# A change to a kernel

A Trainium2 kernel in raw Bass. Each change is traced through the code before it is run; then its result is given, and at the end why.

## The inputs

From the reference program:

~~~python
kernel_name = 'mk_gnn_preln_d1_gnn_r16_673c24'
~~~

The reference program's inputs, by name, type and shape:

~~~text
x: float32 [1024, 512]
src: int32 [16384]
dst: int32 [16384]
L0_gnn_cond: float32 [16, 256, 512]
L0_gnn_bn_w: float32 [512]
L0_gnn_bn_b: float32 [512]
L0_gnn_gcn_in_w: float32 [512, 512]
L0_gnn_gcn_in_b: float32 [512]
L0_gnn_gcn_out_w: float32 [512, 512]
L0_gnn_gcn_out_b: float32 [512]
L0_gnn_Wq: float32 [4, 512, 512]
L0_gnn_Wk: float32 [4, 512, 512]
L0_gnn_Wv: float32 [4, 512, 512]
L0_gnn_Wo: float32 [4, 512, 512]
L0_gnn_ln2_w: float32 [4, 512]
L0_gnn_ln2_b: float32 [4, 512]
L0_gnn_ln3_w: float32 [4, 512]
L0_gnn_ln3_b: float32 [4, 512]
L0_gnn_geglu_w: float32 [4, 512, 4096]
L0_gnn_geglu_b: float32 [4, 4096]
L0_gnn_ffo_w: float32 [4, 2048, 512]
L0_gnn_ffo_b: float32 [4, 512]
~~~

## The kernel

This version passes the check below. Parts that the changes do not touch are left out, as marked.

~~~python
import concourse.bass as bass
from concourse import mybir
from contextlib import ExitStack
def gnn_preln_kernel(
    nc: bass.Bass,
    x: bass.AP,
    src: bass.AP,
    dst: bass.AP,
    condT: bass.AP,
    pieces: bass.AP,
    cols: bass.AP,
    rows: bass.AP,
    out: bass.AP,
):
# ... lines 15 to 22 left out
    P = 128
    N, D = x.shape
    NT, KC = N // P, D // P
    GROUPS = condT.shape[0]
    M = condT.shape[3] // 2
    PAIRS = 4
    E = src.shape[0] * src.shape[1]
    CHUNKS = E // P
    HALF = N // 2
    L = (pieces.shape[0] - 10) // 32
    UNITS = GROUPS * PAIRS
    MG = 8
# ... lines 35 to 44 left out
    COL = {"bn_w": 0, "bn_b": 4, "ln2_w": 8, "ln2_b": 24, "ln3_w": 40, "ln3_b": 56, "geglu_b": 72}
    EPS = 1e-5
# ... lines 47 to 49 left out
    RING = 8
# ... lines 51 to 55 left out
    Q_SCALE = 0.125
# ... lines 57 to 61 left out
    with ExitStack() as ctx:
        def sb(name, shape, dt, where=ctx):
            return where.enter_context(nc.sbuf_tensor(name, shape, dt))
        def sem(name):
            return ctx.enter_context(nc.semaphore(name))
        stage = sb("stage", [P, 2, 1024], f32)
        o_full = sb("o_full", [P, PAIRS, P], f32)
        full = sb("full", [P, 2, D], f32)
        bias_row = sb("bias_row", [P, D], f32)
        cols_sb = sb("cols_sb", [P, cols.shape[1]], f32)
        ident = sb("ident", [P, P], f32)
        mhalf = sb("mhalf", [P, NT], f32)
# ... lines 74 to 83 left out
        x_stats = sb("x_stats", [P, NT, 6], f32)
        x_mv = sb("x_mv", [P, NT, 2], f32)
        x_veps = sb("x_veps", [P, NT], f32)
# ... lines 87 to 98 left out
        def overlay(*uses):
            made = []
            for use in uses:
                with ExitStack() as where:
                    made.append([sb(*one, where) for one in use])
            big = max(sum(size(one) for one in use) for use in uses)
            ctx.enter_context(nc.sbuf_tensor(f"room_of_{uses[0][0][0]}", [P, big], mybir.dt.int8))
            return made
        def size(one):
            n = 2 if one[2] in (f16, i16) else 4
# ... lines 109 to 116 stand in the diff
            [("oh_s", [P, RING, P], f16), ("oh_d", [P, RING, HALF], f16), ("iota0", [P, SLOTS + 1], f16),
             ("iota1", [P, HALF], f16), ("shift", [P, HALF], f16), ("minus", [P, P], f16),
# ... lines 119 to 121 left out
        (w_hi,), (_, dig_h, xs_a) = overlay(
            [("w_hi", [P, 4, KC, D], f32r)],
            [("over_wq_hi", [P, KC, D], f32), ("dig_h", [P, NT, HALF], f32), ("xs_a", [P, NT // 2, D], f32)])
        (w_lo,), (_, dig_l, xs_b) = overlay(
            [("w_lo", [P, 4, KC, D], f32r)],
            [("over_wq_lo", [P, KC, D], f32), ("dig_l", [P, NT, HALF], f32), ("xs_b", [P, NT // 2, D], f32)])
# ... lines 128 to 132 left out
        (at_lo,), (counts,), (z1, x1), (v_hi, v_lo), (wg_hi, wg_lo), (hs_lo, pick1, lo_c1, xs_c1) = overlay(
            [("at_lo", [P, NT, N], f32r)],
            [("counts", [P, NT, N], f32)],
            [("z1", [P, NT, D], f32), ("x1", [P, NT, D], f32)],
            [("v_hi", [P, 2, 4, D], f32r), ("v_lo", [P, 2, 4, D], f32r)],
# ... lines 138 to 155 stand in the diff
            [("z3", [P, NT, D], f32)],
# ... lines 157 to 196 left out
        def z_end(t):
# ... lines 198 to 204 stand in the diff
            return both_of(f, t)[:, 0:HALF]
        def high_of(f, t):
            return both_of(f, t)[:, HALF:N]
        def xs_of(t):
            return (xs_a, xs_b)[t // (NT // 2)][:, t % (NT // 2), :]
        ps = ctx.enter_context(nc.psum_tensor("ps", [P, 8, 512], f32))
        sums = ps[:, :, :].rearrange("p a n -> p (a n)")
        K_BANK, V_BANK, S_BANK, T_BANK, PV_BANK, X_BANK, Y_BANK = 0, 1, 2, 3, 4, 6, 7
# ... lines 213 to 233 left out
            sem("heavy_ok"), sem("order_mm"), sem("seat_ok"), sem("pick_ok"), sem("pick_mm"), sem("picked"))
# ... lines 235 to 242 stand in the diff
        c_hi, c_lo = sem("c_hi"), sem("c_lo")
# ... lines 244 to 247 left out
        g_mm, xs_ok, xs_hi_ok, xs_lo_ok, agg_mm, gcn_ok = (
            sem("g_mm"), sem("xs_ok"), sem("xs_hi_ok"), sem("xs_lo_ok"), sem("agg_mm"), sem("gcn_ok"))
# ... lines 250 to 252 left out
        s_mm, mx_ok, exp_ok, rinv_ok, pn_ok = (sem("s_mm"), sem("mx_ok"), sem("exp_ok"), sem("rinv_ok"),
                                               sem("pn_ok"))
# ... lines 255 to 261 stand in the diff
                                                      sem("h_att"), sem("z3_ok"), sem("h_bias"))
        t3_mm, full3_ok, x3_hi_ok, x3_ok = sem("t3_mm"), sem("full3_ok"), sem("x3_hi_ok"), sem("x3_ok")
        u_mm, gel_ok, ff_ok, f_hi_ok, f_ok, ffo_mm, h_ffo = (
            sem("u_mm"), sem("gel_ok"), sem("ff_ok"), sem("f_hi_ok"), sem("f_ok"), sem("ffo_mm"),
            sem("h_ffo"))
# ... lines 267 to 271 left out
        def wait_apart(eng, on, value):
            eng.wait_ge(on, value)
            eng.sem_inc(waited, 1)
        def bits(ap):
            return ap.bitcast(f32)
# ... lines 277 to 312 left out
            return t_sum(n, tiles).rearrange("p t (k n) -> p t k n", n=P)
# ... lines 314 to 319 stand in the diff
            sp.dma_start(ends_i[:, 1, :], dst).then_inc(ends_in, 16)
            for half in range(2):
                r = slice(half * NT // 2, (half + 1) * NT // 2)
                sp.dma_start(x1[:, r, :], x.rearrange("(t p) d -> p t d", p=P)[:, r, :]).then_inc(x_in[half], 16)
            sp.dma_start(cols_sb[:, :], cols).then_inc(cols_in, 16)
# ... lines 325 to 418 left out
        def _(pool):
# ... lines 420 to 440 left out
            def rsqrt(k):
                wait_apart(pool, ln, 2 * k + 2)
                pool.tensor_scalar(veps[:, :], mv[:, 1:2], EPS, None, ALU.add).then_inc(rs, 1)
                pool.wait_ge(rs, 2 * k + 1)
                pool.tensor_tensor(rstd[:, :], veps[:, :], mhalf[:, 0:1], ALU.pow).then_inc(rs, 1)
# ... lines 446 to 466 left out
            pool.tensor_scalar(x_veps[:, 0:KC], x_mv[:, 0:KC, 1], EPS, None, ALU.add).then_inc(b_rs, 1)
            pool.wait_ge(b_rs, 1)
            pool.tensor_tensor(x_veps[:, KC:2 * KC], x_veps[:, 0:KC], mhalf[:, 0:KC], ALU.pow).then_inc(b_rs, 1)
            pool.wait_ge(deg_ok, 1)
            pool.tensor_tensor(dinv[:, :], deg[:, :], mhalf[:, :], ALU.pow).then_inc(dinv_ok, 1)
# ... lines 472 to 494 stand in the diff
                    for ks in (slice(0, 2), slice(2, KC)):
                        last = pool.tensor_tensor(xT3_lo[t // 4][:, ks, r],
                                                  z3[:, t, :].rearrange("p (k n) -> p k n", n=P)[:, ks, :],
# ... lines 498 to 510 left out
                def set_low(q, c):
# ... lines 512 to 520 left out
                    if full_set:
                        pool.tensor_tensor(lo[:, A21, :], stage[:, r % 2, 0:256], bits(hi[:, A21, :]),
                                           ALU.subtract).then_inc(w_ok, 1)
                    else:
                        pool.tensor_tensor(lo[:, 3:7, :], sums_s[:, :, :], bits(hi[:, 3:7, :]),
# ... lines 526 to 533 stand in the diff
                f_low(0, 0, 0, 0)
# ... lines 535 to 554 left out
                ahead_low(5)
# ... lines 556 to 562 stand in the diff
            def w_high(n, slot, place):
                wait_apart(act, stage_in[slot], 8 * n + (16 if slot == 0 else 8))
                act.activation(place, stage[:, slot, :], ACT.Copy).then_inc(w_hi_ok, 1)
            def cond_high(n, slot, part, raw):
                act.activation(cond_hi[slot][:, 2 * part:2 * part + 2, :].rearrange("p k n -> p (k n)"), raw[:, part, :],
                               ACT.Copy).then_inc(c_hi, 1)
# ... lines 569 to 591 left out
            def z1_of(t):
                act.wait_ge(x_rs, 4)
                act.activation(z1[:, t, :], x1[:, t, :], ACT.Identity, scale=x_rstd[:, t:t + 1],
                               bias=x_nm[:, t:t + 1]).then_inc(x0_ok, 1)
# ... lines 596 to 675 left out
            def code_weigh(j):
                place = ring_of(j)[0][:, j % RING, :]
# ... lines 678 to 700 left out
            act.wait_ge(at_out, 32)
# ... lines 702 to 708 stand in the diff
                    act.wait_ge(v_mm, u + 1)
                    act.activation(v_hi[:, slot, mc, :], ps[:, bank, :], ACT.Copy).then_inc(v_hi_ok, 1)
# ... lines 711 to 730 stand in the diff
                    act.activation(oT_hi[:, :, :], o_full[:, :, :], ACT.Copy).then_inc(o_hi_ok, 1)
                def x3_high(t):
                    wait_apart(act, t3_mm, NT * l + t + 1)
                    for k in range(KC):
                        last = act.activation(z3[:, t, k * P:(k + 1) * P],
                                              ps[:, T3_BANK[t], k * P:(k + 1) * P], ACT.Identity,
                                              scale=cols_sb[:, bass.ds(COL["ln3_w"] + KC * l + k, 1)],
                                              bias=cols_sb[:, bass.ds(COL["ln3_b"] + KC * l + k, 1)])
# ... lines 739 to 743 left out
                def piece_high(r, place):
                    wait_apart(act, stage_in[r % 2], 16 * (FIRST_PIECES // 2 + LOADS * l + loads(r)))
# ... lines 746 to 752 stand in the diff
                    act.wait_ge(mx_ok, u + 1)
                    for b in range(2):
                        e = act.activation(pe_[:, b, :], ps[:, S_BANK, b * M:(b + 1) * M], ACT.Exp,
                                           bias=nmx[:, b:b + 1], accum_out=rsum[:, b:b + 1])
                    e.then_inc(exp_ok, 1)
                    if not (first or last and p == 3):
                        k_high(u + 1)
                    if opens_last:
                        x3_high(0)
                    if p == 2 and last:
                        x3_high(3)
# ... lines 764 to 770 stand in the diff
                        v_high(u + 3, (p + 3) % 4, par if p == 0 else 1 - par)
                    if opens_last:
                        x3_high(1)
                    if p == 1 and last:
                        up_high(1)
                    act.wait_ge(t_mm, u + 1)
                    act.activation(pT[:, :, 0, :], ps[:, T_BANK, :].rearrange("p (c n) -> p c n", n=P),
                                   ACT.Copy)\
# ... lines 779 to 788 stand in the diff
                        x3_high(5)
# ... lines 790 to 818 stand in the diff
                def gate_bias(q, c):
                    return cols_sb[:, bass.ds(COL["geglu_b"] + 32 * l + 16 + 2 * q + c, 1)]
                def gelu(s):
                    wait_apart(act, u_mm, 6 * l + s + 1)
                    act.activation(gel[:, s % 2, :], ps[:, step_bank(0, 0, s, 1), :], ACT.Gelu,
                                   bias=gate_bias(0, s % 2)).then_inc(gel_ok, 1)
# ... lines 825 to 945 left out
        def _(dve):
            dve.sem_inc(o_part_ok, 2)
            dve.sem_inc(h_att, 1)
            def norm_stats(k, parts):
                for n, part in enumerate(parts):
                    st = dve.bn_stats(stats[:, n, :], part)
                st.then_inc(ln, 1)
                wait_apart(dve, ln, 2 * k + 1)
                dve.bn_aggr(mv[:, :], stats[:, 0:len(parts), :].rearrange("p a s -> p (a s)"))\
                    .then_inc(ln, 1)
# ... lines 956 to 1208 left out
            def gcn_out(use, t):
                if use:
                    dve.wait_ge(g_mm, NT + t + 1)
                    dve.wait_ge(x1_ok, NT + t + 1)
                    dve.scalar_tensor_tensor(h[:, t, :], ps[:, t, :], dinv[:, t:t + 1], z_end(t),
                                             ALU.mult, ALU.add).then_inc(res_ok, 1)
                else:
                    dve.wait_ge(agg_mm, t + 1)
                    dve.scalar_tensor_tensor(h[:, t, :], ps[:, t, :], dinv[:, t:t + 1], bias_row[:, :],
                                             ALU.mult, ALU.add).then_inc(gcn_ok, 1)
# ... lines 1219 to 1241 left out
            def z2_of(g, k, place=z2):
                norm_wait(k)
                dve.tensor_scalar(place[:, :], h[:, g, :], mv[:, 0:1], rstd[:, 0:1],
                                  ALU.subtract, ALU.mult).then_inc(z2_ok, 1)
# ... lines 1246 to 1265 stand in the diff
                                      ALU.subtract).then_inc(v_ok, 1)
                def k_low(u):
# ... lines 1268 to 1287 stand in the diff
                    dve.wait_ge(pv_mm, u + 1)
# ... lines 1289 to 1302 left out
                def softmax(u):
# ... lines 1304 to 1306 left out
                    for b in range(2):
# ... lines 1308 to 1326 stand in the diff
                        v_low(u + 3, (p + 3) % 4, par if p == 0 else 1 - par)
                    if p == 0 and not first:
                        o_low(g - 1)
# ... lines 1330 to 1347 stand in the diff
                    if p == 2 and last:
                        x3_low(2)
                        x3_low(3)
                def residual(g, k):
                    dve.wait_ge(wo_mm, GROUPS * l + g + 1)
                    dve.tensor_tensor(h[:, g, :], h[:, g, :], ps[:, Y_BANK, :], ALU.add).then_inc(h_att, 1)
                    wait_apart(dve, h_att, GROUPS * l + g + 2)
                    norm_stats(k, [h[:, g, :]])
                def z3_of(g, k):
                    norm_wait(k)
                    dve.tensor_scalar(z3[:, g, :], h[:, g, :], mv[:, 0:1], rstd[:, 0:1],
                                      ALU.subtract, ALU.mult).then_inc(z3_ok, 1)
                    if not (isinstance(g, int) and g >= NT - 2):
                        add_bias(g)
                def add_bias(g):
                    dve.wait_ge(z3_ok, GROUPS * l + g + 1)
                    dve.tensor_tensor(h[:, g, :], h[:, g, :], bias_row[:, :], ALU.add).then_inc(h_bias, 1)
                def up_low(r):
                    n = FIRST_PIECES + PIECES * l + r
# ... lines 1367 to 1377 stand in the diff
                    wait_apart(dve, x3_ok, 2 + NT * l + t)
                    dve.tensor_tensor(xT3_lo[t // 4][:, :, r], z3[:, t, :].rearrange("p (k n) -> p k n", n=P),
                                      bits(xT3_hi[t // 4][:, :, r]), ALU.subtract).then_inc(x3_ok, 1)
                def body(g, par, last=False, ahead=True):
                    u, gg = UNITS * l + PAIRS * g, GROUPS * l + g
                    for p in range(1, 4):
                        unit(u + p, gg, p, par, last, t=g)
                    if ahead:
                        cond_low(GROUPS * l + g + 2, par, 0, stage)
                    if not last:
                        unit(u + 4, gg + 1, 0, 1 - par, t=g + 1)
                        if ahead:
                            cond_low(GROUPS * l + g + 2, par, 1, stage)
                    else:
# ... lines 1392 to 1414 stand in the diff
                    return cols_sb[:, bass.ds(COL["geglu_b"] + 32 * l + 2 * q + c, 1)]
                def mlp_step(s):
# ... lines 1417 to 1419 left out
                    dve.scalar_tensor_tensor(ff[:, s % 2, :], ps[:, step_bank(0, 0, s, 0), :], value_bias(0, s % 2),
                                             gel[:, s % 2, :], ALU.add, ALU.mult).then_inc(ff_ok, 1)
# ... lines 1422 to 1478 left out
                def full_set(e):
# ... lines 1480 to 1483 left out
                    dve.scalar_tensor_tensor(ff[:, e, :], ps[:, (z, x)[e], :], value_bias(1, 0), gel[:, e, :],
                                             ALU.add, ALU.mult).then_inc(ff_ok, 1)
                def add_down(q, tiles):
                    for t in tiles:
# ... lines 1488 to 1502 stand in the diff
                x3_low(NT - 1)
# ... lines 1504 to 1517 left out
                for q in range(1, MG):
# ... lines 1519 to 1530 left out
                            cond_low(GROUPS * l + GROUPS, 0, part, stage)
# ... lines 1532 to 1538 stand in the diff
            def product(bank, steps, first=True, last=True):
                n = len(steps)
                for i, (l_hi, l_lo, r_hi, r_lo) in enumerate(steps):
                    pe.matmul(bank, l_hi, r_hi, start=(first and i == 0), stop=False)
                    pe.matmul(bank, l_hi, r_lo, start=False, stop=False)
                    end = pe.matmul(bank, l_lo, r_hi, start=False, stop=(last and i == n - 1))
                return end
# ... lines 1546 to 1713 left out
            with pe.Fori(0, L) as l:
# ... lines 1715 to 1743 left out
                def pv_product(u, p, slot):
                    pe.wait_ge(pT_ok, u + 1)
                    pe.wait_ge(o_part_ok, u + 1)
                    for b in range(2):
# ... lines 1748 to 1755 left out
                        last = pe.matmul(both, v_hi[:, slot, 2 * b + 1, r],
# ... lines 1757 to 1778 stand in the diff
                                               for p in range(PAIRS)]).then_inc(wo_mm, 1)
# ... lines 1780 to 1825 left out
                def set_product(q, c):
# ... lines 1827 to 1851 left out
# ... lines 1852 to 1866 stand in the diff
                        mlp_product(0, 0, 0, 0, slice(0, 2 * P))
# ... lines 1868 to 1877 left out
                    if p == 3 and last:
                        pe.wait_ge(full3_ok, NT * l + 4)
                        mlp_product(0, 0, 0, 1, slice(0, 2 * P))
# ... lines 1881 to 1890 stand in the diff
                    if p == 2 and last:
                        t3(4)
                    if p == 3 and last:
# ... lines 1894 to 1928 stand in the diff
                    if q < MG - 1:
                        pe.wait_ge(ff_ok, 32 * l + 4 * q + 6)
                    for t in range(NT):
                        if q == MG - 1 and t < 4:
                            pe.wait_ge(h_ffo, 64 * l + 8 * q - 3 + t)
# ... lines 1934 to 2017 left out
    D = a["x"].shape[1]
    P, L = 128, a["Wq"].shape[0]
# ... lines 2020 to 2051 left out
~~~

## The check

Each version is built for the chip and then run in the instruction-level simulator with its race detector on. The run must end, and the outputs must be finite and agree with the reference within bounds. A version can fail by a data race, a semaphore race, a deadlock, NaN or inf, wrong values, a read of memory that it has not written, or a refusal by the build. The simulator fills memory that was never written with NaN and refuses most reads of bytes that still belong to an earlier tile.

## Change 1, to the kernel above

~~~diff
--- before.py
+++ after.py
@@ -109,8 +109,9 @@
             for d in one[1][1:]:
                 n *= d
             return n
-        (oT_hi, oT_lo), (sums_s,) = overlay(
+        (oT_hi, oT_lo), (z2_b, z2_c), (sums_s,) = overlay(
             [("oT_hi", [P, PAIRS, P], f32r), ("oT_lo", [P, PAIRS, P], f32r)],
+            [("z2_b", [P, D], f32), ("z2_c", [P, D], f32)],
             [("sums_s", [P, 4, 256], f32)])
         (h,), (oh_s, oh_d, iota0, iota1, shift, minus, before, ones16, ind, ge, per_col, need_row), (_, raw0) = overlay(
             [("h", [P, NT, D], f32)],
@@ -138,18 +139,18 @@
             [("wg_hi", [P, 2, KC, 2, 256], f32r), ("wg_lo", [P, 2, KC, 2, 256], f32r)],
             [("hs_lo", [P, NT, D], f32r), ("pick1", [P, NT, PICKS], f32r), ("lo_c1", [P, N], f32r),
              ("xs_c1", [P, D], f32r)])
-        (x0T,), (oh_s2, oh_d2), (at16,), (kT_hi, kT_lo, pT), (wf_hi, wf_lo) = overlay(
+        (x0T,), (oh_s2, oh_d2), (at16,), (kT_hi, kT_lo, pT, xT2_hi), (wf_hi, wf_lo) = overlay(
             [("x0T", [P, KC, N], f32)],
             [("oh_s2", [P, RING, P], f16), ("oh_d2", [P, RING, HALF], f16)],
             [("at16", [P, NT, N], i16)],
             [("kT_hi", [P, 2 * M], f32r), ("kT_lo", [P, 2 * M], f32r),
-             ("pT", [P, 4, 2, P], f32r)],
+             ("pT", [P, 4, 2, P], f32r), ("xT2_hi", [P, KC, HALF], f32r)],
             [("wf_hi", [P, 2, 2, D], f32r), ("wf_lo", [P, 2, 2, D], f32r)])
-        (d_low, d_high), (xs_hi,), (pe_, pn, q_sb, z2, xT2_hi, xT2_lo), (f0_hi, f0_lo) = overlay(
+        (d_low, d_high), (xs_hi,), (pe_, pn, z2, xT2_lo), (f0_hi, f0_lo) = overlay(
             [("d_low", [P, CHUNKS, 32], f16), ("d_high", [P, 32, CHUNKS], f16)],
             [("xs_hi", [P, NT, D], f32r)],
-            [("p_exp", [P, 2, M], f32), ("p_norm", [P, 2, M], f32), ("q_sb", [P, D], f32),
-             ("z2", [P, D], f32), ("xT2_hi", [P, KC, P], f32r), ("xT2_lo", [P, KC, P], f32r)],
+            [("p_exp", [P, 2, M], f32), ("p_norm", [P, 2, M], f32), ("z2", [P, D], f32),
+             ("xT2_lo", [P, KC, HALF], f32r)],
             [("f0_hi", [P, 2, N], f32r), ("f0_lo", [P, 2, N], f32r)])
         (xs_lo,), (z3,), (f1_hi, f1_lo) = overlay(
             [("xs_lo", [P, NT, D], f32r)],
@@ -198,7 +199,8 @@
             if t < 4:
                 return stage[:, t // 2, t % 2 * D:(t % 2 + 1) * D]
             return (gel, ff)[t // 6][:, t % 2, :]
-        z2_first = o_full[:, :, :].rearrange("p a n -> p (a n)")
+        def flat(ap):
+            return ap.rearrange("p a n -> p (a n)")
         def both_of(f, t):
             return (counts if f == 0 else dig_h)[:, t, 0:HALF].bitcast(i16)
         def low_of(f, t):
@@ -235,8 +237,8 @@
         code_ok, square_ok = sem("code_ok"), sem("square_ok")
         ge_ok, ge_mm, bank_ok, srt_ok = sem("ge_ok"), sem("ge_mm"), sem("bank_ok"), sem("srt_ok")
         d_apart_ok, steps_ok, stairs_ok, d_low_ok, d_oh_ok, b_ln, b_rs = sem("d_apart_ok"), sem("steps_ok"), sem("stairs_ok"), sem("d_low_ok"), sem("d_oh_ok"), sem("b_ln"), sem("b_rs")
-        ln = sem("ln")
-        rs = sem("rs")
+        ln, first_ln = sem("ln"), sem("first_ln")
+        rs, first_rs = sem("rs"), sem("first_rs")
         x_ln, x_rs, x1_ok, x_end_ok = sem("x_ln"), sem("x_rs"), sem("x1_ok"), sem("x_end_ok")
         x0_ok, x0_far, res_ok, x0_mm, x0T_ok = sem("x0_ok"), sem("x0_far"), sem("res_ok"), sem("x0_mm"), sem("x0T_ok")
         bn_ok, bnf_ok, y_far, y_hi, y_lo = sem("bn_ok"), sem("y_far"), sem("bnf_ok"), sem("y_hi"), sem("y_lo")
@@ -255,7 +257,7 @@
         t_mm, pT_hi_ok, pT_ok, pv_mm = sem("t_mm"), sem("pT_hi_ok"), sem("pT_ok"), sem("pv_mm")
         z2_ok, t2_mm, full2_ok, x2_hi_ok, x2_ok = (sem("z2_ok"), sem("t2_mm"), sem("full2_ok"),
                                                    sem("x2_hi_ok"), sem("x2_ok"))
-        q_mm, q_ok, qt_mm, qb_hi_ok, qb_ok, qb_zero = (sem("q_mm"), sem("q_ok"), sem("qt_mm"),
+        q_mm, q_ok, qb_hi_ok, qb_ok, qb_zero = (sem("q_mm"), sem("q_ok"),
                                                        sem("qb_hi_ok"), sem("qb_ok"), sem("qb_zero"))
         o_part_ok = sem("o_part_ok")
         o_hi_ok, o_ok, wo_mm, h_att, z3_ok, h_bias = (sem("o_hi_ok"), sem("o_ok"), sem("wo_mm"),
@@ -314,6 +316,18 @@
         T_TILES = (slice(0, 3), slice(3, 4))
         pre = full[:, 0, :]
         pre_5 = full[:, 1, :]
+        FIRST = 4
+        z2_first = [flat(o_full[:, :, :]), z2_b[:, :], z2_c[:, :], full[:, 1, :]]
+        first_stats, first_mv = x_stats[:, 0:FIRST, :], x_mv[:, 0:FIRST, :]
+        first_veps, first_rstd = x_veps[:, 0:FIRST], x_veps[:, FIRST:2 * FIRST]
+        FIRST_BANK = (X_BANK, Y_BANK, PV_BANK, PV_BANK + 1)
+        NORMS = GROUPS + GROUPS - FIRST
+        def ln2_index(t):
+            return max(0, 2 * t - 1)
+        def ln3_index(t):
+            return 2 * t + 2 if t < 2 else t + 4
+        def q_of(t):
+            return z3[:, FIRST + t % FIRST, :]
         @block.sync
         def _(sp):
             sp.dma_start(ends_i[:, 0, :], src).then_inc(ends_in, 16)
@@ -472,23 +486,36 @@
             def zero_q():
                 pool.memset(bits(qbd_hi[:, :, :, :]), 0.0).then_inc(qb_zero, 1)
                 pool.memset(bits(qbd_lo[:, :, :, :]), 0.0).then_inc(qb_zero, 1)
-            rsqrt(0)
+            def first_rsqrt(use):
+                wait_apart(pool, first_ln, 2 * FIRST * (use + 1))
+                pool.tensor_scalar(first_veps, first_mv[:, :, 1], EPS, None, ALU.add).then_inc(first_rs, 1)
+                wait_apart(pool, first_rs, 2 * use + 1)
+                pool.tensor_tensor(first_rstd, first_veps, mhalf[:, 0:FIRST], ALU.pow).then_inc(first_rs, 1)
             pool.wait_ge(agg_mm, NT)
             pool.wait_ge(low_out, 32)
             zero_q()
+            first_rsqrt(0)
             with pool.Fori(0, L) as l:
-                norm0 = 2 * NT * l
-                def x2_low(g):
-                    pool.wait_ge(x2_hi_ok, GROUPS * l + g + 1)
-                    pool.tensor_tensor(xT2_lo[:, :, :].rearrange("p k n -> p (k n)"), full[:, 0, :],
-                                       bits(xT2_hi[:, :, :].rearrange("p k n -> p (k n)")),
-                                       ALU.subtract).then_inc(x2_ok, 1)
-                rsqrt(norm0 + 1)
-                x2_low(1)
-                with pool.Fori(1, GROUPS - 1) as g:
-                    rsqrt(norm0 + 2 * g)
-                    rsqrt(norm0 + 2 * g + 1)
-                    x2_low(g + 1)
+                norm0 = NORMS * l
+                def first_x2_low(k):
+                    pool.wait_ge(full2_ok, 2 * FIRST * l + k + 1)
+                    pool.wait_ge(x2_hi_ok, 2 * FIRST * l + k + 1)
+                    pool.tensor_tensor(xT2_lo[:, k, :], z3[:, k, :], bits(xT2_hi[:, k, :]), ALU.subtract)\
+                        .then_inc(x2_ok, 1)
+                def x2_low(t):
+                    r = slice(t * P, (t + 1) * P)
+                    pool.wait_ge(x2_hi_ok, 2 * FIRST * l + FIRST + t + 1)
+                    pool.tensor_tensor(xT2_lo[:, :, r], full[:, 0, :].rearrange("p (k n) -> p k n", n=P),
+                                       bits(xT2_hi[:, :, r]), ALU.subtract).then_inc(x2_ok, 1)
+                for k in range(2):
+                    first_x2_low(k)
+                for t in range(GROUPS - 1):
+                    if t < FIRST:
+                        rsqrt(norm0 + ln2_index(t))
+                    if t:
+                        rsqrt(norm0 + ln3_index(t - 1))
+                    if t < FIRST:
+                        x2_low(t)
                 def x3_low(t):
                     r = slice(t % 4 * P, (t % 4 + 1) * P)
                     pool.wait_ge(x3_hi_ok, NT * l + t + 1)
@@ -526,8 +553,8 @@
                                            ALU.subtract).then_inc(w_ok, 1)
                 x3_low(0)
                 x3_low(1)
-                rsqrt(norm0 + 2 * NT - 2)
-                rsqrt(norm0 + 2 * NT - 1)
+                rsqrt(norm0 + ln3_index(NT - 2))
+                rsqrt(norm0 + ln3_index(NT - 1))
                 wait_apart(pool, x3_ok, 2 + NT * l + NT)
                 down_low(0)
                 set_low(1, 0)
@@ -556,7 +583,7 @@
                 wait_apart(pool, f_ok, 2 + 32 * l + 32)
                 zero_q()
                 ahead_low(6)
-                rsqrt(norm0 + 2 * NT)
+                first_rsqrt(l + 1)
                 ahead_low(7)
         @block.scalar
         def _(act):
@@ -702,7 +729,7 @@
             for part in range(2):
                 cond_high(0, 0, part, raw0)
             act.wait_ge(agg_mm, NT)
-            with act.Fori(0, L) as l:
+            for l in range(L):
                 def raw_here(n):
                     wait_apart(act, raw_in, 16 * GROUPS * l + 16 * n + 16)
                 def v_high(u, mc, slot, bank=V_BANK):
@@ -711,20 +738,30 @@
                 def k_high(u):
                     act.wait_ge(k_mm, u + 1)
                     act.activation(kT_hi[:, :], ps[:, K_BANK, :], ACT.Copy).then_inc(k_hi_ok, 1)
-                def x2_high(g):
-                    act.wait_ge(full2_ok, g + 1)
-                    act.activation(xT2_hi[:, :, :].rearrange("p k n -> p (k n)"), full[:, 0, :], ACT.Copy)\
-                        .then_inc(x2_hi_ok, 1)
-                def q_copy(g):
-                    act.wait_ge(q_mm, g + 1)
-                    act.activation(q_sb[:, :], ps[:, Y_BANK, :], ACT.Copy, scale=Q_SCALE).then_inc(q_ok, 1)
-                def q_high(g):
-                    act.wait_ge(qt_mm, g + 1)
+                def first_x2_high(k):
+                    wait_apart(act, t2_mm, 2 * FIRST * l + k + 1)
+                    act.activation(xT2_hi[:, k, :], ps[:, FIRST_BANK[k], :], ACT.Identity,
+                                   scale=cols_sb[:, bass.ds(COL["ln2_w"] + KC * l + k, 1)],
+                                   bias=cols_sb[:, bass.ds(COL["ln2_b"] + KC * l + k, 1)]).then_inc(x2_hi_ok, 1)
+                def x2_high(t):
+                    act.wait_ge(full2_ok, 2 * FIRST * l + FIRST + t + 1)
+                    act.activation(xT2_hi[:, :, t * P:(t + 1) * P], full[:, 0, :].rearrange("p (k n) -> p k n", n=P),
+                                   ACT.Copy).then_inc(x2_hi_ok, 1)
+                def q_copy(use, p):
+                    bank = (X_BANK, Y_BANK)[p % 2] if use else FIRST_BANK[p]
+                    act.wait_ge(q_mm, 2 * FIRST * l + FIRST * use + p + 1)
+                    act.activation(z3[:, FIRST:2 * FIRST, p * P:(p + 1) * P],
+                                   ps[:, bank, :].rearrange("d (t n) -> d t n", n=P), ACT.Copy, scale=Q_SCALE)\
+                        .then_inc(q_ok, 1)
+                def q_high(t):
+                    act.wait_ge(q_ok, 2 * FIRST * l + FIRST * (t // FIRST) + FIRST)
+                    if t:
+                        act.wait_ge(s_mm, UNITS * l + PAIRS * t)
                     for e in range(2):
                         r = slice(64 * e, 64 * e + 64)
                         last = act.activation(
                             qbd_hi[r, :, :, r],
-                            ps[r, X_BANK, :].rearrange("d (p b n) -> d p b n", p=PAIRS, b=2), ACT.Copy)
+                            q_of(t)[r, :].rearrange("d (p b n) -> d p b n", p=PAIRS, b=2), ACT.Copy)
                     last.then_inc(qb_hi_ok, 1)
                 def o_high(g):
                     act.wait_ge(o_part_ok, 2 + PAIRS * g + PAIRS)
@@ -746,7 +783,7 @@
                     act.activation(place, stage[:, r % 2, :], ACT.Copy).then_inc(w_hi_ok, 1)
                 def up_high(r):
                     piece_high(r, up_place(0, 0, r))
-                def unit(u, g, p, par, last=False, first=False, opens_last=False):
+                def unit(u, g, p, par, t, last=False, first=False, opens_last=False):
                     if first:
                         act.wait_ge(s_mm, u + 1)
                         k_high(u + 1)
@@ -764,7 +801,7 @@
                     if p == 3 and last:
                         x3_high(4)
                     if p == 3 and not last:
-                        q_high(g + 1)
+                        q_high(t + 1)
                     if p == 0 and not first:
                         o_high(g - 1)
                     if not (last and p >= 1):
@@ -779,10 +816,11 @@
                         .then_inc(pT_hi_ok, 1)
                     if opens_last:
                         up_high(0)
-                    if p == 1 and not last:
-                        x2_high(g + 1)
-                    if p == 2 and not last:
-                        q_copy(g + 1)
+                    if p == 1 and t < FIRST:
+                        x2_high(t)
+                    if p == 2 and t == FIRST - 1:
+                        for n in range(PAIRS):
+                            q_copy(1, n)
                     if p == 1 and last:
                         x3_high(2)
                     if p == 3 and last:
@@ -790,29 +828,30 @@
                 def body(g, par, last=False, ahead=True):
                     u, gg = UNITS * l + PAIRS * g, GROUPS * l + g
                     for p in range(1, 4):
-                        unit(u + p, gg, p, par, last)
+                        unit(u + p, gg, p, par, g, last)
                         if ahead and p == 2:
                             raw_here(g + 2)
                             cond_high(g + 2, par, 0, stage)
                         if ahead and p == 3:
                             cond_high(g + 2, par, 1, stage)
                     if not last:
-                        unit(u + 4, gg + 1, 0, 1 - par, opens_last=isinstance(g, int) and g == GROUPS - 2)
+                        unit(u + 4, gg + 1, 0, 1 - par, g + 1, opens_last=(g == GROUPS - 2))
                 v_high(UNITS * l, 0, 0, V_BANK)
-                x2_high(GROUPS * l)
+                for k in range(KC):
+                    first_x2_high(k)
                 v_high(UNITS * l + 1, 1, 0, V_BANK + 1)
                 k_high(UNITS * l)
+                v_high(UNITS * l + 2, 2, 0, V_BANK + 2)
                 raw_here(1)
                 for part in range(2):
                     cond_high(1, 1, part, stage)
-                q_copy(GROUPS * l)
-                v_high(UNITS * l + 2, 2, 0, V_BANK + 2)
+                for p in range(PAIRS):
+                    q_copy(0, p)
                 act.wait_ge(qb_zero, 2 * l + 2)
-                q_high(GROUPS * l)
-                unit(UNITS * l, GROUPS * l, 0, 0, first=True)
-                with act.Fori(0, GROUPS // 2 - 1) as i:
-                    body(2 * i, 0)
-                    body(2 * i + 1, 1)
+                q_high(0)
+                unit(UNITS * l, GROUPS * l, 0, 0, 0, first=True)
+                for g in range(GROUPS - 2):
+                    body(g, g % 2)
                 body(GROUPS - 2, 0, ahead=False)
                 body(GROUPS - 1, 1, last=True, ahead=False)
                 o_high(GROUPS * l + GROUPS - 1)
@@ -1246,20 +1285,39 @@
             dve.wait_ge(row_in, 16)
             for t in range(2):
                 gcn_out(0, t)
+            def first_stats_of(use, t):
+                dve.bn_stats(first_stats[:, t, :], h[:, t, :]).then_inc(first_ln, 1)
+            def first_aggregates(use):
+                wait_apart(dve, first_ln, 2 * FIRST * use + FIRST)
+                for t in range(FIRST):
+                    dve.bn_aggr(first_mv[:, t, :], first_stats[:, t, :]).then_inc(first_ln, 1)
+            def first_z2(use):
+                wait_apart(dve, first_ln, 2 * FIRST * use + 2 * FIRST)
+                wait_apart(dve, first_rs, 2 * use + 2)
+                for t in range(FIRST):
+                    dve.tensor_scalar(z2_first[t], h[:, t, :], first_mv[:, t, 0:1], first_rstd[:, t:t + 1],
+                                      ALU.subtract, ALU.mult).then_inc(z2_ok, 1)
             dve.wait_ge(gcn_ok, 1)
-            norm_stats(0, [h[:, 0, :]])
+            first_stats_of(0, 0)
             first_w_low(9)
             for t in range(2, 4):
                 gcn_out(0, t)
+            dve.wait_ge(gcn_ok, 3)
+            for t in range(1, 3):
+                first_stats_of(0, t)
             for part in range(2):
                 cond_low(0, 0, part, raw0)
             dve.wait_ge(c_lo, 2)
-            for t in range(4, NT):
+            gcn_out(0, 4)
+            dve.wait_ge(gcn_ok, 4)
+            first_stats_of(0, 3)
+            first_aggregates(0)
+            for t in range(5, NT):
                 gcn_out(0, t)
             dve.wait_ge(gcn_ok, NT)
-            z2_of(0, 0, z2_first)
+            first_z2(0)
             with dve.Fori(0, L) as l:
-                norm0 = 2 * NT * l
+                norm0 = NORMS * l
                 def v_low(u, mc, slot, bank=V_BANK):
                     dve.wait_ge(v_hi_ok, u + 1)
                     dve.tensor_tensor(v_lo[:, slot, mc, :], ps[:, bank, :], bits(v_hi[:, slot, mc, :]),
@@ -1268,20 +1326,31 @@
                     dve.wait_ge(k_hi_ok, u + 1)
                     dve.tensor_tensor(kT_lo[:, :], ps[:, K_BANK, :], bits(kT_hi[:, :]), ALU.subtract)\
                         .then_inc(k_ok, 1)
-                def x2_full(g):
-                    dve.wait_ge(t2_mm, g + 1)
+                def first_x2_full(k):
+                    wait_apart(dve, t2_mm, 2 * FIRST * l + k + 1)
+                    dve.tensor_scalar(z3[:, k, :], ps[:, FIRST_BANK[k], :],
+                                      cols_sb[:, bass.ds(COL["ln2_w"] + KC * l + k, 1)],
+                                      cols_sb[:, bass.ds(COL["ln2_b"] + KC * l + k, 1)],
+                                      ALU.mult, ALU.add).then_inc(full2_ok, 1)
+                def first_x2_low(k):
+                    wait_apart(dve, full2_ok, 2 * FIRST * l + k + 1)
+                    dve.wait_ge(x2_hi_ok, 2 * FIRST * l + k + 1)
+                    dve.tensor_tensor(xT2_lo[:, k, :], z3[:, k, :], bits(xT2_hi[:, k, :]), ALU.subtract)\
+                        .then_inc(x2_ok, 1)
+                def x2_full(t):
+                    dve.wait_ge(t2_mm, 2 * FIRST * l + FIRST + t + 1)
                     for k in range(KC):
                         last = dve.tensor_scalar(full[:, 0, k * P:(k + 1) * P], ps[:, X_BANK, k * P:(k + 1) * P],
                                                  cols_sb[:, bass.ds(COL["ln2_w"] + KC * l + k, 1)],
                                                  cols_sb[:, bass.ds(COL["ln2_b"] + KC * l + k, 1)],
                                                  ALU.mult, ALU.add)
                     last.then_inc(full2_ok, 1)
-                def q_low(g):
+                def q_low(g, t):
                     dve.wait_ge(qb_hi_ok, g + 1)
                     for e in range(2):
                         r = slice(64 * e, 64 * e + 64)
                         last = dve.tensor_tensor(
-                            qbd_lo[r, :, :, r], ps[r, X_BANK, :].rearrange("d (p b n) -> d p b n", p=PAIRS, b=2),
+                            qbd_lo[r, :, :, r], q_of(t)[r, :].rearrange("d (p b n) -> d p b n", p=PAIRS, b=2),
                             bits(qbd_hi[r, :, :, r]), ALU.subtract)
                     last.then_inc(qb_ok, 1)
                 def o_part(u, p):
@@ -1308,19 +1377,19 @@
                         last = dve.tensor_scalar(pn[:, b, :], pe_[:, b, :], rinv[:, b:b + 1], None, ALU.mult)
                     last.then_inc(pn_ok, 1)
                 def unit(u, g, p, par, last=False, first=False, t=0):
-                    ln2 = p == 0 and not (isinstance(t, int) and t == GROUPS - 1)
-                    ln3 = p == 1 and not (isinstance(t, int) and t == 0)
+                    ln2 = p == 0 and t < FIRST
+                    ln3 = p == 1 and t > 0
                     if first:
                         k_low(u + 1)
                     softmax(u)
                     if not (first or last and p == 3):
                         k_low(u + 1)
                     if ln2:
-                        norm_stats(norm0 + (1 if first else 2 * t), [h[:, t + 1, :]])
+                        norm_stats(norm0 + ln2_index(t), [h[:, FIRST + t, :]])
                     if ln3:
-                        residual(t - 1, norm0 + 2 * t + (0 if last else 1))
+                        residual(t - 1, norm0 + ln3_index(t - 1))
                     if p == 3 and not last:
-                        q_low(g + 1)
+                        q_low(g + 1, t + 1)
                     if not first:
                         o_part(u - 1, (p + 3) % 4)
                     if not (last and p >= 1):
@@ -1330,18 +1399,18 @@
                     if p == 3 and last:
                         x3_low(p + 1)
                     if ln2:
-                        z2_of(t + 1, norm0 + (1 if first else 2 * t))
+                        z2_of(FIRST + t, norm0 + ln2_index(t))
                     if ln3:
-                        z3_of(t - 1, norm0 + 2 * t + (0 if last else 1))
+                        z3_of(t - 1, norm0 + ln3_index(t - 1))
                     dve.wait_ge(pT_hi_ok, u + 1)
                     dve.tensor_tensor(pT[:, :, 1, :], ps[:, T_BANK, :].rearrange("p (c n) -> p c n", n=P),
                                       bits(pT[:, :, 0, :]), ALU.subtract)\
                         .then_inc(pT_ok, 1)
                     if not (last and p == 3):
                         maxima(u + 1)
-                    if p == 1 and not last:
-                        x2_full(g + 1)
-                    if isinstance(t, int) and t == GROUPS - 1 and p == 0:
+                    if p == 1 and t < FIRST:
+                        x2_full(t)
+                    if t == GROUPS - 1 and p == 0:
                         up_low(0)
                     if p == 1 and last:
                         up_low(1)
@@ -1367,11 +1436,6 @@
                     wait_apart(dve, w_hi_ok, n + 1)
                     dve.tensor_tensor(up_place(1, 0, r), stage[:, r, :], bits(up_place(0, 0, r)), ALU.subtract)\
                         .then_inc(w_ok, 1)
-                def x2_low(g):
-                    dve.wait_ge(x2_hi_ok, g + 1)
-                    dve.tensor_tensor(xT2_lo[:, :, :].rearrange("p k n -> p (k n)"), full[:, 0, :],
-                                      bits(xT2_hi[:, :, :].rearrange("p k n -> p (k n)")),
-                                      ALU.subtract).then_inc(x2_ok, 1)
                 def x3_low(t):
                     r = slice(t % 4 * P, (t % 4 + 1) * P)
                     wait_apart(dve, x3_hi_ok, NT * l + t + 1)
@@ -1392,23 +1456,22 @@
                         o_part(u + 3, 3)
                         x3_low(5)
                         o_low(gg)
-                x2_full(GROUPS * l)
                 v_low(UNITS * l, 0, 0, V_BANK)
-                x2_low(GROUPS * l)
+                for k in range(KC):
+                    first_x2_full(k)
+                for k in range(2, KC):
+                    first_x2_low(k)
                 v_low(UNITS * l + 1, 1, 0, V_BANK + 1)
                 k_low(UNITS * l)
+                v_low(UNITS * l + 2, 2, 0, V_BANK + 2)
                 for part in range(2):
                     cond_low(GROUPS * l + 1, 1, part, stage)
-                v_low(UNITS * l + 2, 2, 0, V_BANK + 2)
-                q_low(GROUPS * l)
+                q_low(GROUPS * l, 0)
                 maxima(UNITS * l)
                 unit(UNITS * l, GROUPS * l, 0, 0, first=True)
                 dve.wait_ge(row_in, 16 * l + 32)
-                body(0, 0)
-                with dve.Fori(0, GROUPS // 2 - 2) as i:
-                    body(2 * i + 1, 1)
-                    body(2 * i + 2, 0)
-                body(GROUPS - 3, 1)
+                for g in range(GROUPS - 2):
+                    body(g, g % 2)
                 body(GROUPS - 2, 0, ahead=False)
                 body(GROUPS - 1, 1, last=True, ahead=False)
                 def value_bias(q, c):
@@ -1488,15 +1551,17 @@
                         dve.wait_ge(ffo_mm, 64 * l + 8 * q + t + 1)
                         dve.tensor_tensor(h[:, t, :], h[:, t, :], ps[:, down_bank(q, t), :], ALU.add)\
                             .then_inc(h_ffo, 1)
-                        if q == MG - 1 and t == 1:
-                            wait_apart(dve, h_ffo, 64 * l + 64 - NT + 1)
-                            norm_stats(norm0 + 2 * NT, [h[:, 0, :]])
+                        if q == MG - 1 and 1 <= t <= FIRST:
+                            wait_apart(dve, h_ffo, 64 * l + 64 - NT + t)
+                            first_stats_of(l + 1, t - 1)
+                        if q == MG - 1 and t == FIRST + 1:
+                            first_aggregates(l + 1)
                 add_bias(NT - 2)
                 x3_low(NT - 2)
                 t_sums(0, (1,))
-                residual(NT - 1, norm0 + 2 * NT - 1)
+                residual(NT - 1, norm0 + ln3_index(NT - 1))
                 t_sums(0, (3,))
-                z3_of(NT - 1, norm0 + 2 * NT - 1)
+                z3_of(NT - 1, norm0 + ln3_index(NT - 1))
                 mlp_step(0)
                 t_low(1, 0)
                 t_sums(0, (2,))
@@ -1532,7 +1597,7 @@
                     add_down(q - 1, range(3, NT))
                 add_down(MG - 1, range(NT))
                 wait_apart(dve, h_ffo, 64 * l + 64)
-                z2_of(0, norm0 + 2 * NT, z2_first)
+                first_z2(l + 1)
             gcn_end()
         @block.tensor
         def _(pe):
@@ -1757,22 +1822,29 @@
                                          pT[:, 2 * b + 1, :, :].rearrange("p t n -> p (t n)"),
                                          start=False, stop=True)
                     last.then_inc(pv_mm, 1)
-                def t2(g, place=z2):
-                    pe.wait_ge(z2_ok, g + 1)
+                def first_t2():
+                    pe.wait_ge(z2_ok, 2 * FIRST * l + FIRST)
                     for k in range(KC):
-                        last = pe.transpose(ps[:, X_BANK, k * P:(k + 1) * P], place[:, k * P:(k + 1) * P], ident[:, :])
+                        for t in range(FIRST):
+                            last = pe.transpose(ps[:, FIRST_BANK[k], t * P:(t + 1) * P],
+                                                z2_first[t][:, k * P:(k + 1) * P], ident[:, :])
+                        last.then_inc(t2_mm, 1)
+                def t2(t):
+                    pe.wait_ge(z2_ok, 2 * FIRST * l + FIRST + t + 1)
+                    for k in range(KC):
+                        last = pe.transpose(ps[:, X_BANK, k * P:(k + 1) * P], z2[:, k * P:(k + 1) * P], ident[:, :])
                     last.then_inc(t2_mm, 1)
-                def q_product(g, first=False):
-                    pe.wait_ge(x2_ok, g + 1)
-                    if not first:
-                        pe.wait_ge(h_att, g)
-                    product(ps[:, Y_BANK, :], [(xT2_hi[:, k, :], xT2_lo[:, k, :], w_hi[:, 0, k, :], w_lo[:, 0, k, :])
-                                               for k in range(KC)]).then_inc(q_mm, 1)
-                def q_transpose(g):
-                    pe.wait_ge(q_ok, g + 1)
-                    for p in range(PAIRS):
-                        last = pe.transpose(ps[:, X_BANK, p * P:(p + 1) * P], q_sb[:, p * P:(p + 1) * P], ident[:, :])
-                    last.then_inc(qt_mm, 1)
+                def q_product(use, p):
+                    if p == 0:
+                        pe.wait_ge(x2_ok, 2 * FIRST * l + FIRST * use + FIRST)
+                    if use and p == 0:
+                        pe.wait_ge(h_att, GROUPS * l + FIRST)
+                    if use and p >= 2:
+                        pe.wait_ge(q_ok, 2 * FIRST * l + FIRST + p - 1)
+                    bank = (X_BANK, Y_BANK)[p % 2] if use else FIRST_BANK[p]
+                    r = slice(p * P, (p + 1) * P)
+                    product(ps[:, bank, :], [(w_hi[:, 0, k, r], w_lo[:, 0, k, r], xT2_hi[:, k, :], xT2_lo[:, k, :])
+                                             for k in range(KC)]).then_inc(q_mm, 1)
                 def wo_product(g):
                     pe.wait_ge(o_ok, g + 1)
                     product(ps[:, Y_BANK, :], [(oT_hi[:, p, :], oT_lo[:, p, :], w_hi[:, 3, p, :], w_lo[:, 3, p, :])
@@ -1852,15 +1924,13 @@
                     if q == 1:
                         pe.wait_ge(t_lo_ok, 7 * l + 7)
                     block_product(v, A22, c, moving_t(4), first=False)
-                def unit(u, g, p, par, last=False, first=False, opens_last=False, group0=False):
+                def unit(u, g, p, par, t, last=False, first=False, opens_last=False):
                     if not (first or last and p == 3):
                         k_product(u + 1, (p + 1) % 4, par if p < 3 else 1 - par)
                     if opens_last:
                         t3(0)
-                    if p == 1 and not group0:
+                    if p == 1 and t:
                         wo_product(g - 1)
-                    if p == 3 and not last:
-                        q_transpose(g + 1)
                     if p == 3 and last:
                         pe.wait_ge(w_ok, FIRST_PIECES + PIECES * l + 2)
                         pe.wait_ge(x3_ok, 2 + NT * l + 2)
@@ -1881,10 +1951,11 @@
                     p_transpose(u)
                     if not (last and p == 3):
                         s_product(u + 1, g if p < 3 else g + 1, (p + 1) % 4)
-                    if p == 2 and not last:
-                        q_product(g + 1)
-                    if p == 1 and not last:
-                        t2(g + 1)
+                    if p == 2 and t == FIRST - 1:
+                        for n in range(PAIRS):
+                            q_product(1, n)
+                    if p == 1 and t < FIRST:
+                        t2(t)
                     if p == 1 and last:
                         pe.wait_ge(v_ok, UNITS * l + UNITS)
                         t3(2)
@@ -1894,35 +1965,31 @@
                         t3(5)
                         pe.wait_ge(x3_ok, 2 + NT * l + 4)
                         mlp_product(0, 0, 0, 0, slice(2 * P, HALF))
-                def body(g, i, par, last=False):
+                def body(g, par, last=False):
                     u, gg = UNITS * l + PAIRS * g, GROUPS * l + g
                     for p in range(1, 4):
-                        unit(u + p, gg, p, par, last, group0=isinstance(g, int) and g == 0)
+                        unit(u + p, gg, p, par, g, last)
                     if not last:
-                        unit(u + 4, gg + 1, 0, 1 - par, opens_last=isinstance(g, int) and g == GROUPS - 2)
+                        unit(u + 4, gg + 1, 0, 1 - par, g + 1, opens_last=(g == GROUPS - 2))
                     else:
                         pv_product(u + 3, 3, par)
                 pe.wait_ge(w_ok, PIECES * l + FIRST_PIECES)
                 wait_apart(pe, c_lo, 2 * GROUPS * l + 2)
                 v_product(None, 0, 0, V_BANK)
-                t2(GROUPS * l, z2_first)
+                first_t2()
                 v_product(None, 1, 0, V_BANK + 1)
                 k_product(UNITS * l, 0, 0)
-                q_product(GROUPS * l, first=True)
                 v_product(None, 2, 0, V_BANK + 2)
-                q_transpose(GROUPS * l)
+                for p in range(PAIRS):
+                    q_product(0, p)
                 pe.wait_ge(k_ok, UNITS * l + 1)
                 k_product(UNITS * l + 1, 1, 0)
                 pe.wait_ge(v_ok, UNITS * l + 2)
                 s_product(UNITS * l, GROUPS * l, 0)
-                unit(UNITS * l, GROUPS * l, 0, 0, first=True)
-                body(0, 0, 0)
-                with pe.Fori(0, GROUPS // 2 - 2) as i:
-                    body(2 * i + 1, i, 1)
-                    body(2 * i + 2, i + 1, 0)
-                body(GROUPS - 3, GROUPS // 2 - 2, 1)
-                body(GROUPS - 2, GROUPS // 2 - 1, 0)
-                body(GROUPS - 1, GROUPS // 2 - 1, 1, last=True)
+                unit(UNITS * l, GROUPS * l, 0, 0, 0, first=True)
+                for g in range(GROUPS - 1):
+                    body(g, g % 2)
+                body(GROUPS - 1, 1, last=True)
                 def down_product(q):
                     pe.wait_ge(w_ok, FIRST_PIECES + PIECES * l + DOWN_PIECE[q] + 1)
                     pe.wait_ge(f_ok, 2 + 32 * l + 4 * q + 4)
~~~

### Trace

1. The hunks, in order.
- Overlays: `z2_b`, `z2_c` join the `oT_hi` room. `xT2_hi` becomes [P,KC,HALF] and moves to the `kT` room; `xT2_lo` widens; `q_sb` goes.
- `z2_first` becomes four places: `o_full`, `z2_b`, `z2_c`, `full[:,1]`.
- Semaphores: `first_ln` and `first_rs` come, `qt_mm` goes.
- New names: `FIRST = 4`, `FIRST_BANK = (6,7,4,5)`, `NORMS = 12`, the index helpers, `q_of` in `z3[:,4:8]`.
- Pool: `first_rsqrt`, `first_x2_low`, and an unrolled group loop.
- ACT: layers unrolled, `first_x2_high`, batched `q_copy`, and `q_high` from SBUF.
- DVE: first statistics, `first_x2_full`, `first_x2_low`, new norm indices.
- PE: `first_t2`, and `q_product(use,p)` giving Q already transposed.

2. Rooms. With N=1024, D=512, M=256, the `kT` room holds 2048+2048+4096+8192 = 16384 bytes, equal to `wf_hi`+`wf_lo`. The exp room holds 2048+2048+2048+8192 = 14336, under `f0`'s 16384. `z2_b`+`z2_c` take 4096, equal to `sums_s`. No room grows.

3. Norm indices. `ln2_index` gives 0,1,3,5 for t=0..3; `ln3_index` gives 2,4,6,7,8,9,10,11. DVE meets them as 0, 1, 2, 3, 4, 5, 6, 7, ... , 11. Pool's loop runs rsqrt 0; 1,2; 3,4; 5,6; 7; 8; 9, then 10 and 11 later. The two sequences agree, and the next layer begins at 12.

4. First statistics. Use 0: four `bn_stats` bring `first_ln` to 4, four aggregates to 8. Pool waits 8, then `first_rs` reaches 1 and 2, which DVE waits for. Use l+1: tile t-1 is read after `h_ffo` reaches 64l+56+t, the value its own add gives. `x_mv` and `x_veps` were already overwritten by the batch-norm lines in Pool (`x_veps[:, KC:2 * KC]`), so their old values are not being kept.

5. Counts per layer. `z2_ok`, `t2_mm`, `full2_ok`, `x2_hi_ok`, `x2_ok`, `q_mm` and `q_ok` all gain 4+4. Layer 1's first wait on `t2_mm` is 8+0+1 = 9, which matches. `x2_ok` has two incrementing engines, but PE waits only for 8l+4 and 8l+8, each needing every increment so far. No ambiguity follows.

6. Could `full[:,0]` be rewritten by `x2_full(t+1)` while Pool still reads it in `x2_low(t)`? PE no longer waits for `x2_ok` each group. Pool issues `x2_low(0)` before rsqrt(1), and DVE's `z2_of(5,...)` waits for that rsqrt. The Trainium skill's GPSIMD notes make each Q7 core FIFO and completion a join of all eight, so the later increment covers the earlier read. ACT's read is covered through Pool's wait on `x2_hi_ok`. Ordered.

7. Does Q storage collide with LN3 storage? `q_of(4)` is read at t=3,p=3 and `z3_of(4)` writes `z3[:,4]` at t=5,p=1. `q_of(7)` is read at t=6,p=3 and `z3_of(7)` comes after the last group. `q_copy(1,n)` overwrites `z3[:,4:8]` at t=3,p=2; `q_of(3)` was consumed at t=2,p=3, with `qb_ok` feeding the score products. The places stay disjoint in time. `z3` over `f1` at a layer's start follows `h_ffo` 64l+64, so PE's reads are over.

8. Q layout. `w_hi[:,0,k,r]` is stationary and `xT2_hi[:,k,:]` moves 512 tokens, so bank p holds pair p's 128 dimensions by four tiles. `q_copy` spreads them to `z3[:,4+t,pP:(p+1)P]`, the former transposed layout. Values agree.

9. Second Q batch. At t=3,p=2 PE waits `x2_ok` 8l+8 and `h_att` 8l+4; `residual(2)` gives 8l+4 at t=3,p=1. For p=2 it waits `q_ok` 8l+5, and p=3 waits 8l+6. ACT reaches `q_copy(1,0)` after `t_mm`, which PE issued earlier. No cycle. The next `wo_product` waits `o_ok`, behind ACT's copies.

10. `q_high(t+1)` lost its `qt_mm` wait but has `s_mm` at UNITS*l+4(t+1), the products of group t. `q_low` follows `qb_hi_ok`. The write to `qbd` is covered.

11. Layer start, PSUM. PE: `first_t2()` fills banks 6,7,4,5, one `t2_mm` increment each. ACT: `wait_apart(act, t2_mm, 2 * FIRST * l + k + 1)` then reads `ps[:, FIRST_BANK[k], :]`. DVE: `wait_apart(dve, t2_mm, 2 * FIRST * l + k + 1)` then reads `ps[:, FIRST_BANK[k], :]`. Is one of these reads held behind the other? For k=0, l=0, both wait on `t2_mm` ≥ 1 and nothing else. DVE's preceding `v_low` waits `v_hi_ok` 1, which ACT gives just before its own `first_x2_high(0)`. Both queues then stand at bank 6, and so on through 7, 4 and 5.

12. The old `x2_high` read `full[:,0]` in SBUF after `full2_ok`, so DVE alone read the bank. `v_low`, `k_low`, the `pT` subtraction and the exp all wait for the other engine's semaphore before touching the same bank. The new pair has no such link: `x2_hi_ok` and `full2_ok` are joined only afterwards, in `first_x2_low`. The Trainium skill's PSUM page names this case: ScalarE read with VectorE read of one bank and quadrant raises the collision error, with mostly wrong data. Both reads cover all 128 partitions of the bank.

13. Remaining places. PE's overwrite of those banks by `q_product(0,p)` waits for all four `x2_ok`, which cover both readers. `z2` is rewritten only after `t2_mm`. Any hidden uses of `full[:,1]` before the first layer would be in left-out lines.

14. Weighing. Counts, rooms, layouts and the Q batches hold. What remains is the unordered pair of ACT and DVE reads of banks 6,7,4,5 at each layer's start, a bank conflict by the PSUM rule and met in the first layer. It involves no write, so a detector that counts only pairs with a write would let it through; that keeps a pass possible. The forecast is a PSUM bank conflict.

Verdict before the run: it fails with a data race (chance of passing: 48 in 100).

### Result

The version failed with a data race.

~~~text
PsumBankConflict: PSUM bank conflict (core 0): Activation READ(ps) and the earlier DVE READ(ps) both use PSUM bank 6, partitions 0-31, and nothing orders them: the earlier instruction is DVE instruction #513 and engine Activation is only synchronized with DVE instructions through #511.
Prior Instruction I-6430 : DVE TensorScalarPtr out=[dt.float32@z3_set:[[4096, 128], [1, 512]]] in=[dt.float32@ps_set+3072:[[4096, 128], [1, 512]], dt.float32@cols_sb_set:R[DVE_tmp_6437][[200, 128], [1, 1]], dt.float32@cols_sb_set:R[DVE_tmp_6443][[200, 128], [1, 1]]] op0=AluOpType.mult reverse0=False op1=AluOpType.add reverse1=False apply_transpose=False is_tensor_scalar_addr=False is_scalar_tensor_tensor=False is_tensor_tensor_scan=False negate_second_output=False  update:S[full2_ok]++1
Current Instruction I-2171 : ACT Activation out=[dt.float32r@xT2_hi_set:[[2048, 128], [1, 512]]] in=[dt.float32@ps_set+3072:[[4096, 128], [1, 512]], dt.float32@cols_sb_set+24:[[200, 128], [1, 1]], dt.float32@cols_sb_set+8:[[200, 128], [1, 1]], 0] func=ActivationFunctionType.Identity  update:S[x2_hi_ok]++1
~~~

## Trying a fix

Step 12 found this. Current is ACT's `first_x2_high(0)` and Prior, DVE #513, is `first_x2_full(0)`, both reading bank 6 (`ps_set+3072`); ACT is synchronized only through #511. ACT must wait for `full2_ok`; the same line serves banks 7, 4 and 5.

~~~diff
--- before.py
+++ after.py
@@ -740,5 +740,5 @@
                     act.activation(kT_hi[:, :], ps[:, K_BANK, :], ACT.Copy).then_inc(k_hi_ok, 1)
                 def first_x2_high(k):
-                    wait_apart(act, t2_mm, 2 * FIRST * l + k + 1)
+                    wait_apart(act, full2_ok, 2 * FIRST * l + k + 1)
                     act.activation(xT2_hi[:, k, :], ps[:, FIRST_BANK[k], :], ACT.Identity,
                                    scale=cols_sb[:, bass.ds(COL["ln2_w"] + KC * l + k, 1)],
~~~

`full2_ok` reaches 8l+k+1 on completion of DVE's read of bank k's data, and DVE itself waited for `t2_mm`, so ACT follows both the transpose and the other reader. `first_x2_full` never waits for ACT's later copies, so no cycle forms. The main risk is a second fault hidden behind this one, perhaps in `full[:, 1]`, `x_stats` or other places whose uses stand in left-out lines. Chance of passing: 74 in 100.

The patched version passed the check.

The run confirms that waiting for `full2_ok` orders each pair of reads and that no further fault stopped the check; it was not run on a chip. The patch cures the fault with one line. ACT still takes its value from PSUM, but it gives up starting on a bank beside DVE: its read of a bank now begins after DVE's has completed. The rule does not fix which reader goes first: a wait of DVE for `x2_hi_ok` before its read would order the pair too (not run). The printed code shows no other such pair to mend.

## Why change 1 failed

Two engines that use one PSUM bank and quadrant need an order between them, even when both only read. The rule comes from the message and from the PSUM page of the Trainium skill, which reports that overlapping ScalarE and VectorE reads raise `PSUM_COLLISION` and mostly return wrong data. Before the change, ACT's `full2_ok` wait and its SBUF source kept this copy off the bank. A chip run would be exposed whenever the reads overlap (not run).

The trace in hindsight. Step 11 decided it, by asking what orders the two readers beyond `t2_mm`; step 12 supplied the rule. Step 4 is partly false: "`x_mv` and `x_veps` were already overwritten by the batch-norm lines in Pool" cites `x_veps[:, KC:2 * KC]`. That line writes only `x_veps`, and its companion reads `x_mv[:, 0:KC, 1]`; any earlier writer of `x_mv` is in left-out lines. The doubt in step 14, that a detector might count only pairs with a write, is settled: the message objects to READ against READ. Step 13 left any earlier uses of `full[:,1]` to left-out lines; the patched version keeps that placement and passed the check.

To carry over. When a change lets ScalarE and VectorE both use the same quadrant of one PSUM bank, look for a wait that orders the two accesses against each other, even when neither writes PSUM. A common wait on one TensorE semaphore does not order them.
